# A change to a kernel

A Trainium2 kernel in raw Bass. Each change is traced through the code before it is run; then its result is given, and at the end why.

## The inputs

The reference program's inputs, by name, type and shape:

~~~text
x: float32 [16, 128, 256]
ctx_1024: float32 [16, 128, 256]
g_xattn: float32 [1]
g_ffn: float32 [1]
L0_xattn_wq: float32 [256, 256]
L0_xattn_bq: float32 [256]
L0_xattn_wk: float32 [256, 256]
L0_xattn_bk: float32 [256]
L0_xattn_wv: float32 [256, 256]
L0_xattn_bv: float32 [256]
L0_xattn_wo: float32 [256, 256]
L0_xattn_bo: float32 [256]
L0_ffn_ln_gamma: float32 [256]
L0_ffn_ln_beta: float32 [256]
L0_ffn_Wr: float32 [8, 256]
L0_ffn_W12: float32 [8, 2048, 256]
L0_ffn_W3: float32 [8, 256, 1024]
~~~

## The kernel

This version passes the check below. Parts that the changes do not touch are left out, as marked.

~~~python
from contextlib import ExitStack
import concourse.bass as bass
from concourse import mybir
F32 = mybir.dt.float32
F32R = mybir.dt.float32r
BF16 = mybir.dt.bfloat16
F16 = mybir.dt.float16
I32 = mybir.dt.int32
U32 = mybir.dt.uint32
ALU = mybir.AluOpType
ACT = mybir.ActivationFunctionType
AX_X = mybir.AxisListType.X
P = 128
SEQS, T, D = 16, 128, 256
H, HD = 16, 16
DC = D // P
SB = 2
XCUT = (0, 2, 6, 11, 16)
NSB = SEQS // SB
GH = 4
GPS = H // GH
NG = SB * GPS
E, K, FF = 8, 2, 1024
TOKENS = SEQS * T
CAP = -(-(-(-TOKENS * K * 5 // 4)) // E)
CT = CAP // P
ROW = D + E + 1
# ... lines 28 to 36 left out
CLAMP = 10000.0
# ... lines 38 to 40 left out
LATE = 1.0e6
def gated_block(nc, x, ctxT, gates, biases, wqT, wkT, wvT, woT, bo, gamma, beta, wrT, w12T, w3T, out):
    with ExitStack() as top:
        def sem(name):
            return top.enter_context(nc.semaphore(name))
        def sb(stack, name, shape, dt):
            return stack.enter_context(nc.sbuf_tensor(name, shape, dt))
        buf = nc.dram_tensor("expert_rows", (E * CAP, ROW), F32).ap()
        ident32 = sb(top, "ident32", [P, P], F32)
# ... lines 50 to 80 left out
        wr = sb(pa, "wr", [P, DC, E], F32)
# ... lines 82 to 88 left out
        tg = sb(pa, "tg", [P, 2], F32)
        identb = sb(pa, "identb", [P, P], BF16)
        causal = sb(pa, "causal", [P, GH, T], BF16)
        before = sb(pa, "before", [P, P], BF16)
        onesb = sb(pa, "onesb", [P, P], BF16)
        iota_i = sb(pa, "iota_i", [P, 3, E], I32)
        iota8 = sb(pa, "iota8", [P, E], F32)
        ebase = sb(pa, "ebase", [P, E], BF16)
        limit = sb(pa, "limit", [P, E], F32)
# ... lines 98 to 101 left out
        xr = [sb(pa, f"xr{i}", [P, SB, ROW], F32) for i in range(2)]
        xnT = sb(pa, "xnT", [P, DC, SB * T], F32)
        st2 = sb(pa, "st2", [P, SB, 6], F32)
        mv2 = sb(pa, "mv2", [P, SB, 2], F32)
        lnv = sb(pa, "lnv", [P, SB], F32)
        lnr = sb(pa, "lnr", [P, SB], F32)
        lgc = sb(pa, "lgc", [P, SB, E], F32)
        lgs = sb(pa, "lgs", [P, SB, E], F32)
        lex = sb(pa, "lex", [P, SB, E], F32)
        lsm = sb(pa, "lsm", [P, SB], F32)
        lse = sb(pa, "lse", [P, SB], F32)
        lrc = sb(pa, "lrc", [P, SB], F32)
        top8 = sb(pa, "top8", [P, SB, 8], F32)
        topi = sb(pa, "topi", [P, SB, 8], U32)
        pick = sb(pa, "pick", [P, K, SB, E], F32)
        member = sb(pa, "member", [P, SEQS, E], BF16)
        late = sb(pa, "late", [P, SB, E], F32)
        slot = sb(pa, "slot", [P, SB, E], F32)
        pslot = sb(pa, "pslot", [P, K, SB, E], F32)
# ... lines 121 to 127 left out
        slotu = [sb(pa, f"slotu{i}", [P, K * SB], U32) for i in range(2)]
# ... lines 129 to 142 left out
        bank = [top.enter_context(nc.psum_tensor(f"bank{i}", [P, 512], F32)) for i in range(8)]
        S, Tb, O = bank[0:2], bank[2:4], bank[4:6]
        Xo, Xp = bank[6], bank[7]
# ... lines 146 to 165 left out
        pe_s, dve_max, act_exp = (sem(n) for n in ("pe_s", "dve_max", "act_exp"))
        pe_t, act_hi, dve_lo, pe_pv, dve_os, dve_rec, dve_on = (sem(n) for n in ("pe_t", "act_hi", "dve_lo", "pe_pv", "dve_os", "dve_rec", "dve_on"))
        pe_oT, act_oT, pe_y, dve_x2 = (sem(n) for n in ("pe_oT", "act_oT", "pe_y", "dve_x2"))
        dve_st2, dve_mv2, pool_rs2, pool_xg, pool_xr, dve_xg, dve_xr, pool_tok = (sem(n) for n in (
            "dve_st2", "dve_mv2", "pool_rs2", "pool_xg", "pool_xr", "dve_xg", "dve_xr", "pool_tok"))
        pe_x2T, act_x2T, pe_lg, dve_lg, dve_r, dve_c, act_ex = (sem(n) for n in ("pe_x2T", "act_x2T", "pe_lg", "dve_lg", "dve_r", "dve_c", "act_ex"))
        pool_sent = sem("pool_sent")
        dve_lgs, dve_mem, dve_wp, pe_rk, dve_rk, dve_idx = (sem(n) for n in ("dve_lgs", "dve_mem", "dve_wp", "pe_rk", "dve_rk", "dve_idx"))
        scattered = [sem(f"scattered{i}") for i in range(2)]
# ... lines 175 to 178 left out
        dve_passed, pool_passed = sem("dve_passed"), sem("pool_passed")
        pe_out, dve_ysc = sem("pe_out"), sem("dve_ysc")
        added, added2, expert_added = sem("added"), sem("added2"), sem("expert_added")
        xrows = x.rearrange("(i p) d -> p i d", p=P)
        xv = x_all[:, :].rearrange("p (i d) -> p i d", d=D)
        R_CHAIN = 3
        C_CHAIN = 3
        R_SLOT = 3
        PIECES = 12
# ... lines 188 to 193 stand in the diff
        @block.sync
        def _(sp):
            def load_x(s):
                a, b = XCUT[s], XCUT[s + 1]
                sp.dma_start(xv[:, a:b, :], xrows[:, a:b, :]).then_inc(ld_x[s], 16)
            def load_w(dst, src, done):
                sp.dma_start(dst[:, :, :], src.rearrange("(c p) o -> p c o", p=P)).then_inc(done, 16)
            def load_ctx(n, par):
                sp.dma_start(cT[par][:, :, :], ctxT[:, bass.ds(n * SB * T, SB * T)].rearrange("(c p) t -> p c t", p=P))\
# ... lines 203 to 213 left out
            load_w(wr, wrT, ld_wr)
# ... lines 215 to 222 left out
            def pad(experts):
                for e in experts:
                    sp.dma_start(buf[e * CAP:(e + 1) * CAP, :].rearrange("(j p) w -> p j w", p=P),
# ... lines 226 to 233 left out
            def store_x2(n):
                sp.wait_ge(dve_x2, SB * n + SB)
                sp.dma_start(out[0:TOKENS, :].rearrange("(i p) d -> p i d", p=P)[:, bass.ds(n * SB, SB), :],
                             x_all[:, bass.ds(n * SB * D, SB * D)].rearrange("p (i d) -> p i d", d=D)).then_inc(st_x2, 16)
            def turn(n, par):
                sp.wait_ge(pe_k, n - 1)
                load_ctx(n, par)
                if isinstance(n, int) and n == 2:
                    pad(range(E // 2, E))
                    sp.dma_start(out[TOKENS:TOKENS + CAP, :].rearrange("(j p) d -> p j d", p=P),
                                 zrow[:, :].unsqueeze(1).to_broadcast([P, CT, D])).then_inc(ld_pad, 16)
# ... lines 245 to 275 left out
            for s in range(2):
                sp.wait_ge(scattered[s], 16 * K * SEQS // 2)
            for (o, w), done in zip(CHUNKS, (ld_rows[0], ld_rows_rest)):
# ... lines 279 to 281 left out
                sp.dma_start(rows[0][:, o // P:(o + w) // P, :], buf[o:o + w, :].rearrange("(c p) w -> p c w", p=P)).then_inc(done, 16)
# ... lines 283 to 296 left out
        def _(pool):
# ... lines 298 to 302 left out
            pool.memset(ident32[:, :], 0.0).then_inc(const_mem, 1)
            pool.memset(identb[:, :], 0.0).then_inc(const_mem, 1)
            pool.memset(causal[:, :, :], 0.0).then_inc(const_mem, 1)
            pool.memset(before[:, :], 1.0).then_inc(const_mem, 1)
# ... lines 307 to 311 left out
            pool.iota(iota_i[:, 2, :], pattern=[[CAP, E]], base=CAP, channel_multiplier=0).then_inc(const_mem, 1)
# ... lines 313 to 322 left out
            pool.affine_select(out=causal[:, :, :], in_=causal[:, :, :], compare_op=ALU.is_ge, fill=NEG, base=0,
                               pattern=[[0, GH], [-1, T]], channel_multiplier=1).then_inc(const_ok, 1)
# ... lines 325 to 328 left out
            pool.tensor_scalar(bq4[:, :], bqkv[:, 0, :], HD ** -0.5, None, ALU.mult).then_inc(bias_ok, 1)
            pool.memset(onesb[:, :], 1.0).then_inc(const_ok, 1)
# ... lines 331 to 335 left out
            pool.tensor_copy(iota8[:, :], iota_i[:, 0, :]).then_inc(const_ok, 1)
            pool.tensor_copy(ebase[:, :], iota_i[:, 1, :]).then_inc(const_ok, 1)
            pool.tensor_copy(limit[:, :], iota_i[:, 2, :]).then_inc(const_ok, 1)
# ... lines 339 to 345 left out
            def values_rest(n, par):
                pool.wait_ge(act_v1, n + 1)
                pool.tensor_tensor(vr[:, :, :].rearrange(vh, d=HD), vf[:, :, :].rearrange(vh, d=HD), V3[par][:, :, :, 0:HD], ALU.subtract)\
                    .then_inc(pool_vr, 1)
            def values_third(n, par):
                pool.wait_ge(act_v2, n + 1)
                pool.tensor_tensor(V3[par][:, :, :, 2 * HD:3 * HD], vr[:, :, :].rearrange(vh, d=HD), V3[par][:, :, :, HD:2 * HD], ALU.subtract)\
                    .then_inc(pool_v3, 1)
            def residual(n, par, prev1):
                if prev1:
                    pool.wait_ge(dve_x2, SB * n - SB)
                pool.tensor_tensor(xbo[par][:, :, :], x_all[:, bass.ds(n * SB * D, SB * D)].rearrange("p (i d) -> p i d", d=D),
                                   tbo[:, :].unsqueeze(1).to_broadcast([P, SB, D]), ALU.add).then_inc(pool_xbo, 1)
            def normalize_inputs(n):
                pool.wait_ge(pe_xT, n)
                seqs = bass.ds(n * SB, SB)
                pool.tensor_tensor(xn1[:, :, :], x_all[:, bass.ds(n * SB * D, SB * D)].rearrange("p (i d) -> p i d", d=D),
                                   mv_all[:, seqs, 0].unsqueeze(2).to_broadcast([P, SB, D]), ALU.subtract).then_inc(pool_xc, 1)
                pool.wait_ge(pool_xc, n - 1)
                pool.tensor_tensor(xn1[:, :, :], xn1[:, :, :], rs_all[:, seqs].unsqueeze(2).to_broadcast([P, SB, D]), ALU.mult)\
                    .then_inc(pool_xn1, 1)
            def norm2(m, j):
                i = SB * m + j
                pool.wait_ge(dve_mv2, i + 1).then_inc(pool_passed, 1)
                pool.tensor_scalar(lnv[:, j:j + 1], mv2[:, j, 1:2], 1.0 + EPS, EPS * EPS, ALU.mult, ALU.add).then_inc(pool_rs2, 1)
                pool.wait_ge(pool_rs2, 2 * i + 1)
                pool.tensor_tensor(lnr[:, j:j + 1], lnv[:, j:j + 1], mhalf[:, 0:1], ALU.pow).then_inc(pool_rs2, 1)
            def normalize2(m, mpar, j, reuse):
                i = SB * m + j
                if j == 0 and reuse is not None:
                    pool.wait_ge(scattered[mpar], 16 * K * SB * reuse)
                r = xr[mpar][:, j, 0:D]
                pool.tensor_tensor(r, x_tile(i), mv2[:, j, 0:1].to_broadcast([P, D]), ALU.subtract).then_inc(pool_xg, 1)
                pool.wait_ge(pool_rs2, 2 * i + 2)
                pool.wait_ge(pool_xg, 3 * i + 1)
                pool.tensor_tensor(r, r, lnr[:, j:j + 1].to_broadcast([P, D]), ALU.mult).then_inc(pool_xg, 1)
                pool.wait_ge(pool_xg, 3 * i + 2)
                pool.tensor_tensor(r, r, gab[:, :], ALU.mult).then_inc(pool_xg, 1)
# ... lines 384 to 402 stand in the diff
                if prev1:
                    norm2(n - 1, 0)
                    if cur:
                        normalize2(n - 1, 1 - par, 0, reuse)
                if nxt2:
                    normalize_inputs(n + 2)
# ... lines 409 to 411 left out
                if prev1:
                    norm2(n - 1, 1)
                    if cur:
                        normalize2(n - 1, 1 - par, 1, reuse)
                if prev2 and cur:
                    token_numbers(n - 2, par)
                    dispatch(n - 2, par)
            pool.wait_ge(dve_bo, 1)
            pool.wait_ge(gates_ok, 1)
            then(pool.tensor_scalar(tbo[:, :], bob[:, :], tg[:, 0:1], None, ALU.mult))
# ... lines 422 to 429 left out
            body(2, 0, True, True, True, True, True, None)
            body(3, 1, True, True, True, True, True, 1)
            for i in range(2, NSB // 2 - 1):
                body(2 * i, 0, True, True, True, True, True, i - 1)
                body(2 * i + 1, 1, True, True, True, True, True, i)
            body(NSB - 2, 0, True, True, True, True, False, NSB // 2 - 2)
# ... lines 436 to 445 stand in the diff
            flags = pool.value_load(flag[0:1, 0:1], min_val=0, max_val=2 ** E - 1)
            def add_tile(e, par, c, done):
                pool.wait_ge(dve_ysc, CT * e + c + 1).then_inc(pool_passed, 1)
                pool.indirect_dma_start(out=out, out_offset=bass.IndirectOffsetOnAxis(rows[par][:, c, D + E:ROW].bitcast(U32), 0),
                                        in_=ysc[par][:, c, :], in_offset=None, bounds_check=TOKENS + CAP - 1,
                                        oob_is_err=True, compute_op=ALU.add).then_inc(done, 16)
            def add_rows(e, par):
                for c in range(CT0):
                    add_tile(e, par, c, added)
                before_e = pool.value_load(past[0:1, bass.ds(e, 1)], min_val=0, max_val=E - 1)
                with pool.If(more_rows(flags, e)):
                    for c in range(CT0, CT):
                        add_tile(e, par, c, added2)
                    pool.wait_ge(added, 16 * CT0 * (e + 1)).then_inc(pool_passed, 1)
# ... lines 460 to 464 left out
            with pool.Fori(1, E // 2) as i:
                add_rows(2 * i, 0)
                add_rows(2 * i + 1, 1)
            pool.wait_ge(expert_added, E)
        @block.scalar
# ... lines 470 to 481 stand in the diff
            def queries(n, par, bank):
                act.wait_ge(pe_q, n + 1)
                for t in range(DC):
                    act.activation(q2[par][:, 0, t, :], bank[:, t * SB * T:(t + 1) * SB * T], ACT.Identity, bias=bq4[:, t:t + 1])\
                       .then_inc(act_qh, 1)
            def keys(n, bank):
# ... lines 488 to 491 left out
                for t in range(DC):
                    act.activation(k2[:, 0, t, :], bank[:, t * SB * T:(t + 1) * SB * T], ACT.Identity, bias=bqkv[:, 1, t:t + 1])\
                       .then_inc(act_kh, 1)
            def values(n, bank):
# ... lines 496 to 498 left out
                act.activation(vf[:, :, :], bank[:, :].rearrange("p (b d) -> p b d", d=D), ACT.Copy).then_inc(act_vf, 1)
            def values1(n, par):
# ... lines 501 to 503 left out
                act.activation(V3[par][:, :, :, 0:HD], vf[:, :, :].rearrange("p b (h d) -> p b h d", d=HD), ACT.Copy).then_inc(act_v1, 1)
            def values2(n, par):
                act.wait_ge(pool_vr, n + 1)
                act.activation(V3[par][:, :, :, HD:2 * HD], vr[:, :, :].rearrange("p b (h d) -> p b h d", d=HD), ACT.Copy).then_inc(act_v2, 1)
            def output_columns(i, bank):
                act.wait_ge(pe_oT, i + 1)
                act.activation(oT[:, :, :], bank[:, 0:D].rearrange("p (c t) -> p c t", c=DC), ACT.Copy).then_inc(act_oT, 1)
            def exps(G, g, early):
                act.wait_ge(dve_max, G + 1)
                if not early:
                    act.wait_ge(pe_t, G - 1)
                for h in range(GH):
                    ins = act.activation(p32[g % 2][:, h, :], S[g % 2][:, h * T:(h + 1) * T], ACT.Exp, bias=nm[g % 2][:, h:h + 1])
                ins.then_inc(act_exp, 1)
            def high_probs(G, g, early):
                act.wait_ge(pe_t, G + 1)
                if not early:
                    act.wait_ge(pe_pv, G - 1)
                act.activation(pT[g % 2][:, 0, :, :], Tb[g % 2][:, :].rearrange("p (h t) -> p h t", h=GH), ACT.Copy, scale=PSCALE).then_inc(act_hi, 1)
            def body(n, par, prev1, prev2, cur, nxt):
                for g in range(NG):
                    G = NG * n + g
# ... lines 526 to 539 left out
                    if g == 1 and nxt:
                        keys(n + 1, Xp)
# ... lines 542 to 544 left out
                    elif g == 4 and nxt:
                        queries(n + 1, 1 - par, Xp)
# ... lines 547 to 549 left out
            act.activation(tg[:, :], gate[:, :], ACT.Tanh).then_inc(gates_ok, 1)
            act.wait_ge(ld_b, 16)
            act.wait_ge(ident_ok, 1)
            act.activation(kM[0][:, 1, :, :].rearrange("p h (a t) -> p (h a) t", t=P),
                           ident32[:, :].unsqueeze(1).to_broadcast([P, 2 * H, P]), ACT.Copy, scale=0.0).then_inc(km_zero[0], 1)
            keys(0, K0)
            input_columns(0)
            values(0, Xo)
# ... lines 558 to 560 left out
            act.activation(kM[1][:, 1, :, :].rearrange("p h (a t) -> p (h a) t", t=P),
                           ident32[:, :].unsqueeze(1).to_broadcast([P, 2 * H, P]), ACT.Copy, scale=0.0).then_inc(km_zero[1], 1)
# ... lines 563 to 568 left out
            body(NSB - 2, 0, True, True, True, True)
            body(NSB - 1, 1, True, True, True, False)
            for g in range(2):
                high_probs(NG * NSB - 2 + g, g, False)
                if g == 0:
                    output_columns(SEQS - 2, Xp)
# ... lines 575 to 582 stand in the diff
                                   if (pp_ + kk) % 2 == s and (pp_, kk) <= (par, k))
            def high(i, par, q12):
                k, q = q12 // 4, q12 % 4
                s = (par + k) % 2
                if q == 0:
                    act.wait_ge(ld_st[s], 16 * stage_uses(i, par, k))
                act.activation(Wh[par][:, k, q * QW:(q + 1) * QW], stage[s][:, q * QW:(q + 1) * QW], ACT.Copy)\
                    .then_inc(act_wh, 1)
            def rows_high(e, par, a):
# ... lines 592 to 594 left out
                act.activation(bXh[par][:, d, o:o + w], Xc[a % 2][:, 0:w], ACT.Copy).then_inc(act_bh, 1)
            def hidden_high(e, j):
# ... lines 597 to 599 left out
                act.activation(hH[c][:, f, :], hF[j % 2][:, 0:w], ACT.Copy).then_inc(act_hh, 1)
            act.activation(first_silu[:, :], ident32[:, 0:1], ACT.Silu)
# ... lines 602 to 655 left out
        def _(dve):
# ... lines 657 to 664 left out
            def normalize_inputs(n):
                if not (isinstance(n, int) and n == 0):
                    dve.wait_ge(pe_xT, n)
                for j in range(SB):
                    i = SB * n + j
                    dve.tensor_scalar(xn1[:, j, :], x_tile(i), mv_all[:, bass.ds(i, 1), 0], rs_all[:, bass.ds(i, 1)],
                                      ALU.subtract, ALU.mult).then_inc(dve_xn1, 1)
            def stats2(m, j):
                i = SB * m + j
# ... lines 674 to 757 stand in the diff
                   .then_inc(dve_max, 1)
            def low_probs(G, g):
                dve.wait_ge(act_hi, G + 1)
                dve.scalar_tensor_tensor(pT[g % 2][:, 1, :, :], Tb[g % 2][:, :].rearrange("p (h t) -> p h t", h=GH), PSCALE,
                                         pT[g % 2][:, 0, :, :], ALU.mult, ALU.subtract).then_inc(dve_lo, 1)
            def heads_out(kk, k, early):
                ob = O[k % 2][:, 0:8 * VW].rearrange("p (h w) -> p h w", w=VW)
# ... lines 765 to 767 left out
                dve.tensor_reduce(osum[:, :, :], ob[:, :, 0:3 * HD].rearrange("p h (c d) -> p h d c", d=HD), AX_X, ALU.add)\
                   .then_inc(dve_os, 1)
                dve.reciprocal(orec[k % 2], ob[:, :, 3 * HD]).then_inc(dve_rec, 1)
# ... lines 771 to 773 left out
            def heads_scale(kk, k, seq_before):
                if k % 2 == 0 and seq_before is not None:
                    dve.wait_ge(pe_oT, seq_before + 1)
                dve.tensor_tensor(oN[:, (k % 2) * P:(k % 2 + 1) * P].rearrange("p (h d) -> p h d", d=HD), osum[:, :, :],
                                  orec[k % 2].unsqueeze(2).to_broadcast([P, 8, HD]), ALU.mult).then_inc(dve_on, 1)
            def gated(n, par, b, bank):
# ... lines 780 to 782 left out
                dve.scalar_tensor_tensor(x_tile(i), bank[:, 0:D], tg[:, 0:1], xbo[par][:, b, :], ALU.mult, ALU.add).then_inc(dve_x2, 1)
            def keys_low(n, bank):
                dve.wait_ge(act_kh, DC * (n + 1))
                for t in range(DC):
                    ins = dve.scalar_tensor_tensor(k2[:, 1, t, :], bank[:, t * SB * T:(t + 1) * SB * T], bqkv[:, 1, t:t + 1],
                                                   k2[:, 0, t, :].bitcast(F32), ALU.add, ALU.subtract)
# ... lines 789 to 795 left out
            def body(half, par, prev1, prev2, prev3, cur, nxt):
                n = 2 * half + par
                HPS = 2 * SB
                for g in range(NG):
                    G = NG * n + g
# ... lines 801 to 844 left out
            def zero_keys(par, part, half):
                dve.tensor_scalar(kM[par][:, part, half * H // 2:(half + 1) * H // 2, :].rearrange("p h (a t) -> p (h a) t", t=P),
                                  ident32[:, :].unsqueeze(1).to_broadcast([P, H, P]), 0.0, None, ALU.mult).then_inc(km_zero[par], 1)
# ... lines 848 to 864 left out
            dve.tensor_tensor(bob[:, :], bob[:, :], Tb[0][:, 0:D], ALU.add).then_inc(dve_bo, 1)
# ... lines 866 to 873 left out
                body(i, 1, True, True, True, True, True)
            body(NSB // 2 - 1, 0, True, True, True, True, True)
            body(NSB // 2 - 1, 1, True, True, True, True, False)
            halves = 2 * SEQS
            low_probs(NG * NSB - 2, 0)
            heads_out(halves - 2, 2, False)
# ... lines 880 to 901 stand in the diff
            dve.tensor_tensor(many_e[:, :], many[:, :], two_e[:, :], ALU.mult).then_inc(dve_cnt, 1)
            dve.wait_ge(dve_cnt, 2)
            dve.tensor_reduce(flagf[:, :], many_e[:, :], AX_X, ALU.add).then_inc(dve_cnt, 1)
            dve.wait_ge(dve_cnt, 3)
            dve.tensor_copy(flag[:, :], flagf[:, :]).then_inc(flag_ok, 1)
            dve.tensor_tensor(many_l[:, :, :], many[:, :].unsqueeze(1).to_broadcast([P, E, E]), lower[:, :, :], ALU.mult).then_inc(dve_cnt, 1)
            dve.wait_ge(dve_cnt, 4)
            dve.tensor_reduce(pastf[:, :], many_l[:, :, :], AX_X, ALU.add).then_inc(dve_cnt, 1)
# ... lines 910 to 915 left out
            def low(i, par, q12):
# ... lines 917 to 922 left out
                dve.tensor_tensor(Wl[par][:, k, cols], stage[s][:, cols], Wh[par][:, k, cols].bitcast(F32), ALU.subtract)\
                   .then_inc(dve_wl, 1)
            def rows_low(e, par, a):
# ... lines 926 to 928 left out
                dve.tensor_tensor(bXl[par][:, d, o:o + w], Xc[a % 2][:, 0:w], bXh[par][:, d, o:o + w].bitcast(F32), ALU.subtract)\
# ... lines 930 to 937 left out
            def steps(i, par, c, last, first):
                e = 2 * i + par
                w = CHUNKS[c][1]
                for f in range(FT + 1):
                    j = c * FT + f
                    if f < FT:
# ... lines 944 to 947 left out
                        dve.tensor_tensor(hF[j % 2][:, 0:w], sil[j % 2][:, 0:w], Ub[j % 2][:, 0:w], ALU.mult).then_inc(dve_h, 1)
# ... lines 949 to 1002 left out
        def _(pe):
            def input_columns(n, first, second):
                if first or second:
# ... lines 1006 to 1010 left out
                for c in range(DC):
                    for j in range(SB):
                        ins = nc.tensor.transpose(Xp[:, (c * SB + j) * T:(c * SB + j + 1) * T], xn1[:, j, c * P:(c + 1) * P], ident32[:, :])
                ins.then_inc(pe_xT, 1)
            def queries(n, bank):
                pe.wait_ge(act_xT, n + 1)
                for t in range(DC):
                    for c in range(DC):
                        ins = nc.tensor.matmul(bank[:, t * SB * T:(t + 1) * SB * T], wq[:, c, t * P:(t + 1) * P], xT[:, c, :],
                                               start=(c == 0), stop=(c == DC - 1))
                ins.then_inc(pe_q, 1)
            def keys(n, par, bank, use):
                pe.wait_ge(ld_ctx[par], 16 * use)
                if bank is Xp:
                    pe.wait_ge(act_vf, n + 1)
                for t in range(DC):
                    for c in range(DC):
                        ins = nc.tensor.matmul(bank[:, t * SB * T:(t + 1) * SB * T], wk[:, c, t * P:(t + 1) * P], cT[par][:, c, :],
                                               start=(c == 0), stop=(c == DC - 1))
                ins.then_inc(pe_k, 1)
            def values(n, par, bank):
                if bank is Xp:
                    pe.wait_ge(ld_ctx[par], 16 * (n // 2 + 1))
                    pe.wait_ge(dve_ql, n)
                for b in range(SB):
                    for c in range(DC):
# ... lines 1037 to 1068 stand in the diff
                    pe.wait_ge(dve_ql, n + 1)
                if g < 2:
                    pe.wait_ge(ld_km[g], KM * (n + 1))
                if not early:
                    pe.wait_ge(act_exp, G - 1)
                nc.tensor.matmul(S[g % 2][:, :], identb[:, :], causal[:, :, :], start=True, stop=False)
                for sq, sk in ((0, 0), (0, 1), (1, 0)):
                    ins = nc.tensor.matmul(S[g % 2][:, :], q2[par][:, sq, hq // 2, b * T:(b + 1) * T],
                                           kM[par][:, sk, GH * hq:GH * hq + GH, b * T:(b + 1) * T],
                                           start=False, stop=(sq == 1))
                ins.then_inc(pe_s, 1)
            def prob_columns(G, g, early):
                pe.wait_ge(act_exp, G + 1)
                if isinstance(G, int) and G == 0:
                    pe.wait_ge(dve_bo, 1)
                if not early:
                    pe.wait_ge(dve_lo, G - 1)
                for h in range(GH):
                    ins = nc.tensor.transpose(Tb[g % 2][:, h * T:(h + 1) * T], p32[g % 2][:, h, :], ident32[:, :])
                ins.then_inc(pe_t, 1)
            def weigh_values(G, g, n, par, early):
# ... lines 1090 to 1094 left out
                pe.wait_ge(dve_lo, G + 1)
                for h in range(GH):
                    o = ((g % 2) * GH + h) * VW
                    for s in range(2):
                        ins = nc.tensor.matmul(O[k % 2][:, o:o + VW], pT[g % 2][:, s, h, :], V3[par][:, b, GH * hq + h, :],
# ... lines 1100 to 1106 left out
            def project_out(i, bank):
                pe.wait_ge(act_oT, i + 1)
                for c in range(DC):
                    ins = nc.tensor.matmul(bank[:, 0:D], oT[:, c, :], wo[:, c, :], start=(c == 0), stop=(c == DC - 1))
                ins.then_inc(pe_y, 1)
            def body(n, par, prev1, prev2, prev3, cur, nxt, use):
                for g in range(NG):
                    G = NG * n + g
# ... lines 1115 to 1127 left out
                    elif g == 2 and prev2:
                        pe.wait_ge(dve_x2, SB * (n - 1) + 1)
# ... lines 1130 to 1132 left out
                    elif g == 4 and prev1:
                        if prev2:
                            pe.wait_ge(dve_lg, n - 1)
                        else:
                            pe.wait_ge(dve_x2, SB * (n - 1) + 1)
# ... lines 1138 to 1146 left out
                    if g == 0 and prev1:
                        if prev3:
                            pe.wait_ge(dve_rk, R_SLOT * (n - 3) + 2)
                        elif prev2:
                            pe.wait_ge(dve_x2, SB * (n - 1))
# ... lines 1152 to 1154 left out
                    if g == 7 and prev2:
                        pe.wait_ge(dve_x2, SB * n)
                        ranks(n - 2, Xo)
            def keep_running(bank, n):
                for _ in range(n):
                    nc.tensor.transpose(bank[:, 0:P], ident32[:, :], ident32[:, :])
# ... lines 1161 to 1165 left out
            values(0, 0, Xo)
# ... lines 1167 to 1170 left out
            for c in range(DC):
                ins = nc.tensor.matmul(Tb[0][:, 0:D], bqkv[:, 2, c:c + 1].to_broadcast([P, P]), wo[:, c, :], start=(c == 0), stop=(c == DC - 1))
            ins.then_inc(pe_bo, 1)
            pe.wait_ge(const_ok, CONSTS)
            keep_running(Tb[1], 28)
# ... lines 1176 to 1185 left out
            first, second = SEQS - 2, SEQS - 1
            G = NG * NSB
            prob_columns(G - 2, 0, False)
            pe.wait_ge(act_vf, NSB)
            output_columns(first, Xp)
            weigh_values(G - 3, NG - 3, NSB - 1, 1, False)
            prob_columns(G - 1, 1, False)
            project_out(first, Xp)
            weigh_values(G - 2, NG - 2, NSB - 1, 1, False)
            pe.wait_ge(dve_rk, R_SLOT * (NSB - 3) + 2)
            x2_columns(NSB - 2, 0, Xo)
            weigh_values(G - 1, NG - 1, NSB - 1, 1, False)
# ... lines 1198 to 1213 stand in the diff
            def rows_columns(e, par, use, a):
                if a == 0:
                    pe.wait_ge(ld_rows[par], 16 * use)
                c, d = a // 2, a % 2
                o, w = CHUNKS[c]
                if isinstance(e, int) and e == 0 and a < 2:
# ... lines 1220 to 1222 left out
                for t in range(w // P):
                    ins = nc.tensor.transpose(Xc[a % 2][:, t * P:(t + 1) * P], rows[par][:, o // P + t, d * P:(d + 1) * P], ident32[:, :])
# ... lines 1225 to 1230 left out
            for s in range(2):
                pe.wait_ge(scattered[s], 16 * K * SEQS // 2)
            keep_running(O[0], 22)
            for a in range(2):
                rows_columns(0, 0, 1, a)
            keep_running(O[0], 10)
# ... lines 1237 to 1330 left out
~~~

## The check

Each version is built for the chip and then run in the instruction-level simulator with its race detector on. The run must end, and the outputs must be finite and agree with the reference within bounds. A version can fail by a data race, a semaphore race, a deadlock, NaN or inf, wrong values, a read of memory that it has not written, or a refusal by the build. The simulator fills memory that was never written with NaN and refuses most reads of bytes that still belong to an earlier tile. The race detector takes semaphore waits and drains, with what follows from them, as order. Queue order serves between TensorE's matmuls and transposes, except in the row-tile case below; on another engine it does not order a compute instruction's write after an earlier compute instruction's read, whatever the distance. It also counts as data races, when nothing orders them, two engines on one PSUM bank and 32-partition quadrant, reads included; two matmuls from different row tiles of one tiling mode into one bank and quadrant; and two Pool instructions in which different Q7 cores both read or both write the same 16 partitions, the cores being counted from each operand's start partition. A wait on an engine's compute instruction covers its earlier compute instructions. Most reads of SBUF or PSUM bytes last written under another tensor's name are refused, padding included.

## Change 1, to the kernel above

~~~diff
--- before.py
+++ after.py
@@ -188,6 +188,8 @@
         QW = UNIT // 4
         def more_rows(flags, e):
             return ((flags >> e) & 1) > 0
+        def turn_of(m, one):
+            return (m, 0, SB) if one is None else (m + one, one, one + 1)
         def x_tile(i):
             return x_all[:, bass.ds(i * D, D)]
         block = top.enter_context(nc.Block())
@@ -384,19 +386,22 @@
                 pool.wait_ge(pool_xg, 3 * i + 3)
                 pool.tensor_tensor(r, r, beb[:, :], ALU.add).then_inc(pool_xr, 1)
             def token_numbers(m, mpar):
-                if isinstance(m, int) and m == NSB - 1:
-                    pool.wait_ge(dve_xr, SB).then_inc(pool_passed, 1)
                 pool.tensor_copy(xr[mpar][:, :, D + E:ROW].bitcast(I32), tokid[:, bass.ds(m * SB, SB)].unsqueeze(2)).then_inc(pool_tok, 1)
-            def dispatch(m, mpar):
+            def rows_known(m, one):
                 pool.wait_ge(pool_tok, m + 1).then_inc(pool_passed, 1)
-                pool.wait_ge(dve_wp, m + 1).then_inc(pool_passed, 1)
-                pool.wait_ge(dve_idx, m + 1).then_inc(pool_passed, 1)
+                pool.wait_ge(dve_wp, turn_of(m, one)[0] + 1).then_inc(pool_passed, 1)
+                pool.wait_ge(dve_idx, turn_of(m, one)[0] + 1).then_inc(pool_passed, 1)
+            def scatter(mpar, r, j):
+                c = r * SB + j
+                pool.indirect_dma_start(out=buf, out_offset=bass.IndirectOffsetOnAxis(slotu[mpar][:, c:c + 1], 0),
+                                        in_=xr[mpar][:, j, :], in_offset=None, bounds_check=E * CAP - 1,
+                                        oob_is_err=False).then_inc(scattered[mpar], 16)
+            def dispatch(m, mpar, one=None):
+                s, j0, j1 = turn_of(m, one)
+                rows_known(m, one)
                 for r in range(K):
-                    for j in range(SB):
-                        c = r * SB + j
-                        pool.indirect_dma_start(out=buf, out_offset=bass.IndirectOffsetOnAxis(slotu[mpar][:, c:c + 1], 0),
-                                                in_=xr[mpar][:, j, :], in_offset=None, bounds_check=E * CAP - 1,
-                                                oob_is_err=False).then_inc(scattered[mpar], 16)
+                    for j in range(j0, j1):
+                        scatter(mpar, r, j)
             def body(n, par, prev1, prev2, cur, nxt, nxt2, reuse):
                 if cur:
                     residual(n, par, prev1)
@@ -436,10 +441,16 @@
             body(NSB - 1, 1, True, True, True, False, False, NSB // 2 - 1)
             token_numbers(NSB - 2, 0)
             norm2(NSB - 1, 0)
+            normalize2(NSB - 1, 1, 0, (NSB - 1) // 2)
+            token_numbers(NSB - 1, 1)
+            rows_known(NSB - 2, None)
+            scatter(0, 0, 0)
             norm2(NSB - 1, 1)
-            token_numbers(NSB - 1, 1)
-            dispatch(NSB - 2, 0)
-            dispatch(NSB - 1, 1)
+            scatter(0, 0, 1)
+            for j in range(SB):
+                scatter(0, 1, j)
+            dispatch(NSB - 1, 1, 0)
+            dispatch(NSB - 1, 1, 1)
             pool.memset(lnv[:, :], 1.0).then_inc(pool_sent, 1)
             pool.wait_ge(st_x2, 16 * NSB)
             pool.wait_ge(flag_ok, 2)
@@ -470,12 +481,15 @@
         def _(act):
             act.dma_start(gate[:, :], gates.partition_broadcast(P)).then_inc(ld_g, 16)
             act.dma_start(bqkv[:, :, :], biases).then_inc(ld_b, 16)
-            def exps_of_logits(m):
-                act.wait_ge(dve_lgs, m + 1)
-                act.activation(lex[:, :, :], lgs[:, :, :], ACT.Exp).then_inc(act_ex, 1)
-            def x2_columns(m, bank):
-                act.wait_ge(pe_x2T, m + 1)
-                act.activation(xnT[:, :, :], bank[:, :].rearrange("p (c t) -> p c t", c=DC), ACT.Copy).then_inc(act_x2T, 1)
+            def exps_of_logits(m, one=None):
+                s, j0, j1 = turn_of(m, one)
+                act.wait_ge(dve_lgs, s + 1)
+                act.activation(lex[:, j0:j1, :], lgs[:, j0:j1, :], ACT.Exp).then_inc(act_ex, 1)
+            def x2_columns(m, bank, one=None):
+                s, j0, j1 = turn_of(m, one)
+                act.wait_ge(pe_x2T, s + 1)
+                act.activation(xnT[:, :, j0 * T:j1 * T], bank[:, 0:DC * (j1 - j0) * T].rearrange("p (c t) -> p c t", c=DC), ACT.Copy)\
+                   .then_inc(act_x2T, 1)
             def input_columns(n):
                 act.wait_ge(pe_xT, n + 1)
                 act.activation(xT[:, :, :], Xp[:, :].rearrange("p (c t) -> p c t", c=DC), ACT.Copy, scale=HD ** -0.5).then_inc(act_xT, 1)
@@ -575,8 +589,9 @@
             x2_columns(NSB - 2, Xo)
             output_columns(SEQS - 1, Xp)
             exps_of_logits(NSB - 2)
-            x2_columns(NSB - 1, Xp)
-            exps_of_logits(NSB - 1)
+            for one, bk in ((0, S[0]), (1, S[1])):
+                x2_columns(NSB - 1, bk, one)
+                exps_of_logits(NSB - 1, one)
             def stage_uses(i, par, k):
                 s = (par + k) % 2
                 return 3 * i + sum(1 for pp_, kk in ((0, 0), (0, 1), (0, 2), (1, 0), (1, 1), (1, 2))
@@ -674,84 +689,98 @@
                 dve.wait_ge(dve_x2, i + 1)
                 dve.bn_stats(st2[:, j, :], x_tile(i)).then_inc(dve_st2, 1)
                 dve.wait_ge(dve_st2, i + 1).then_inc(dve_passed, 1)
+                if i >= SB:
+                    dve.wait_ge(pool_xg, 3 * (i - SB) + 1)
                 dve.bn_aggr(mv2[:, j, :], st2[:, j, :]).then_inc(dve_mv2, 1)
-            def normalize2(j):
-                m, mpar = NSB - 1, (NSB - 1) % 2
+            def last_normalize2():
+                m, mpar, j = NSB - 1, (NSB - 1) % 2, SB - 1
                 i = SB * m + j
                 dve.wait_ge(pool_rs2, 2 * i + 2)
-                if j == 0:
-                    dve.wait_ge(scattered[mpar], 16 * K * SB * (m // 2))
+                dve.wait_ge(scattered[mpar], 16 * K * SB * (m // 2))
                 r = xr[mpar][:, j, 0:D]
                 dve.scalar_tensor_tensor(r, x_tile(i), mv2[:, j, 0:1], gab[:, :], ALU.subtract, ALU.mult).then_inc(dve_xg, 1)
-                dve.wait_ge(dve_xg, j + 1)
+                dve.wait_ge(dve_xg, 1)
                 dve.scalar_tensor_tensor(r, r, lnr[:, j:j + 1], beb[:, :], ALU.mult, ALU.add).then_inc(dve_xr, 1)
-            def clip_logits(m, bank):
-                dve.wait_ge(pe_lg, m + 1)
-                dve.tensor_scalar(lgc[:, :, :], bank[:, 0:SB * E].rearrange("p (j e) -> p j e", e=E), -CLAMP, CLAMP, ALU.max, ALU.min)\
+            def clip_logits(m, bank, one=None):
+                s, a, b = turn_of(m, one)
+                dve.wait_ge(pe_lg, s + 1)
+                dve.tensor_scalar(lgc[:, a:b, :], bank[:, 0:(b - a) * E].rearrange("p (j e) -> p j e", e=E), -CLAMP, CLAMP, ALU.max, ALU.min)\
                    .then_inc(dve_lg, 1)
-            def sort_logits(m):
-                dve.wait_ge(dve_lg, m + 1).then_inc(dve_passed, 1)
-                for j in range(SB):
+            def sort_logits(m, one=None):
+                s, a, b = turn_of(m, one)
+                dve.wait_ge(dve_lg, s + 1).then_inc(dve_passed, 1)
+                for j in range(a, b):
                     ins = dve.max(top8[:, j, :], lgc[:, j, :])
                 ins.then_inc(dve_c, 1)
-            def shift_logits(m):
-                dve.wait_ge(dve_c, C_CHAIN * m + 1)
-                dve.tensor_tensor(lgs[:, :, :], lgc[:, :, :], top8[:, :, 0:1].to_broadcast([P, SB, E]), ALU.subtract)\
+            def shift_logits(m, one=None):
+                s, a, b = turn_of(m, one)
+                dve.wait_ge(dve_c, C_CHAIN * s + 1)
+                dve.tensor_tensor(lgs[:, a:b, :], lgc[:, a:b, :], top8[:, a:b, 0:1].to_broadcast([P, b - a, E]), ALU.subtract)\
                    .then_inc(dve_lgs, 1)
-            def sum_exps(m):
-                dve.wait_ge(act_ex, m + 1)
-                dve.tensor_reduce(lsm[:, :], lex[:, :, :], AX_X, ALU.add).then_inc(dve_r, 1)
-            def guard_sum(m):
-                dve.wait_ge(dve_r, R_CHAIN * m + 1)
-                dve.tensor_scalar(lse[:, :], lsm[:, :], 1e-12, None, ALU.add).then_inc(dve_r, 1)
-            def invert_sum(m):
-                dve.wait_ge(dve_r, R_CHAIN * m + 2)
-                dve.reciprocal(lrc[:, :], lse[:, :]).then_inc(dve_r, 1)
-            def sort_experts(m):
-                dve.wait_ge(dve_c, C_CHAIN * m + 1).then_inc(dve_passed, 1)
-                for j in range(SB):
+            def sum_exps(m, one=None):
+                s, a, b = turn_of(m, one)
+                dve.wait_ge(act_ex, s + 1)
+                dve.tensor_reduce(lsm[:, a:b], lex[:, a:b, :], AX_X, ALU.add).then_inc(dve_r, 1)
+            def guard_sum(m, one=None):
+                s, a, b = turn_of(m, one)
+                dve.wait_ge(dve_r, R_CHAIN * s + 1)
+                dve.tensor_scalar(lse[:, a:b], lsm[:, a:b], 1e-12, None, ALU.add).then_inc(dve_r, 1)
+            def invert_sum(m, one=None):
+                s, a, b = turn_of(m, one)
+                dve.wait_ge(dve_r, R_CHAIN * s + 2)
+                dve.reciprocal(lrc[:, a:b], lse[:, a:b]).then_inc(dve_r, 1)
+            def sort_experts(m, one=None):
+                s, a, b = turn_of(m, one)
+                dve.wait_ge(dve_c, C_CHAIN * s + 1).then_inc(dve_passed, 1)
+                for j in range(a, b):
                     ins = dve.max_index(topi[:, j, :], top8[:, j, :], lgc[:, j, :])
                 ins.then_inc(dve_c, 1)
-            def pick_experts(m):
-                dve.wait_ge(dve_c, C_CHAIN * m + 2)
-                dve.tensor_tensor(pick[:, :, :, :], iota8[:, :].unsqueeze(1).unsqueeze(1).to_broadcast([P, K, SB, E]),
-                                  topi[:, :, 0:K].rearrange("p j r -> p r j").unsqueeze(3).to_broadcast([P, K, SB, E]), ALU.is_equal).then_inc(dve_c, 1)
-            def members(m):
-                dve.wait_ge(dve_c, C_CHAIN * m + 3)
-                dve.tensor_tensor(member[:, SB * m:SB * (m + 1), :], pick[:, 0, :, :], pick[:, 1, :, :], ALU.add).then_inc(dve_mem, 1)
-            def gate_columns(m, mpar):
-                dve.wait_ge(dve_r, R_CHAIN * m + 3)
-                dve.scalar_tensor_tensor(xr[mpar][:, :, D:D + E], lex[:, :, :], tg[:, 1:2], lrc[:, :].unsqueeze(2).to_broadcast([P, SB, E]),
-                                         ALU.mult, ALU.mult).then_inc(dve_wp, 1)
-            def shifted_logits(m, bank):
-                clip_logits(m, bank)
-                sort_logits(m)
-                shift_logits(m)
-            def all_probs(m, mpar):
-                sum_exps(m)
-                guard_sum(m)
-                invert_sum(m)
-                gate_columns(m, mpar)
-            def choose_experts(m):
-                sort_experts(m)
-                pick_experts(m)
-                members(m)
-            def slots(m, mpar, bank, probs_between=False):
-                dve.wait_ge(pe_rk, m + 1)
-                rk = bank[:, 0:SB * E].rearrange("p (j e) -> p j e", e=E)
-                dve.tensor_tensor(late[:, :, :], rk, limit[:, :].unsqueeze(1).to_broadcast([P, SB, E]), ALU.is_ge).then_inc(dve_rk, 1)
+            def pick_experts(m, one=None):
+                s, a, b = turn_of(m, one)
+                dve.wait_ge(dve_c, C_CHAIN * s + 2)
+                dve.tensor_tensor(pick[:, :, a:b, :], iota8[:, :].unsqueeze(1).unsqueeze(1).to_broadcast([P, K, b - a, E]),
+                                  topi[:, a:b, 0:K].rearrange("p j r -> p r j").unsqueeze(3).to_broadcast([P, K, b - a, E]), ALU.is_equal)\
+                   .then_inc(dve_c, 1)
+            def members(m, one=None):
+                s, a, b = turn_of(m, one)
+                dve.wait_ge(dve_c, C_CHAIN * s + 3)
+                dve.tensor_tensor(member[:, SB * m + a:SB * m + b, :], pick[:, 0, a:b, :], pick[:, 1, a:b, :], ALU.add).then_inc(dve_mem, 1)
+            def gate_columns(m, mpar, one=None):
+                s, a, b = turn_of(m, one)
+                dve.wait_ge(dve_r, R_CHAIN * s + 3)
+                dve.scalar_tensor_tensor(xr[mpar][:, a:b, D:D + E], lex[:, a:b, :], tg[:, 1:2],
+                                         lrc[:, a:b].unsqueeze(2).to_broadcast([P, b - a, E]), ALU.mult, ALU.mult).then_inc(dve_wp, 1)
+            def shifted_logits(m, bank, one=None):
+                clip_logits(m, bank, one)
+                sort_logits(m, one)
+                shift_logits(m, one)
+            def all_probs(m, mpar, one=None):
+                sum_exps(m, one)
+                guard_sum(m, one)
+                invert_sum(m, one)
+                gate_columns(m, mpar, one)
+            def choose_experts(m, one=None):
+                sort_experts(m, one)
+                pick_experts(m, one)
+                members(m, one)
+            def slots(m, mpar, bank, one=None, probs_between=False):
+                s, a, b = turn_of(m, one)
+                dve.wait_ge(pe_rk, s + 1)
+                rk = bank[:, 0:(b - a) * E].rearrange("p (j e) -> p j e", e=E)
+                dve.tensor_tensor(late[:, a:b, :], rk, limit[:, :].unsqueeze(1).to_broadcast([P, b - a, E]), ALU.is_ge).then_inc(dve_rk, 1)
                 if probs_between:
-                    invert_sum(m)
-                dve.wait_ge(dve_rk, R_SLOT * m + 1)
-                dve.scalar_tensor_tensor(slot[:, :, :], late[:, :, :], LATE, rk, ALU.mult, ALU.add).then_inc(dve_rk, 1)
-                dve.wait_ge(dve_rk, R_SLOT * m + 2)
-                dve.tensor_tensor(pslot[:, :, :, :], pick[:, :, :, :], slot[:, :, :].unsqueeze(1).to_broadcast([P, K, SB, E]), ALU.mult)\
+                    invert_sum(m, one)
+                dve.wait_ge(dve_rk, R_SLOT * s + 1)
+                dve.scalar_tensor_tensor(slot[:, a:b, :], late[:, a:b, :], LATE, rk, ALU.mult, ALU.add).then_inc(dve_rk, 1)
+                dve.wait_ge(dve_rk, R_SLOT * s + 2)
+                dve.tensor_tensor(pslot[:, :, a:b, :], pick[:, :, a:b, :], slot[:, a:b, :].unsqueeze(1).to_broadcast([P, K, b - a, E]), ALU.mult)\
                    .then_inc(dve_rk, 1)
                 if probs_between:
-                    gate_columns(m, mpar)
-                dve.wait_ge(dve_rk, R_SLOT * m + 3)
+                    gate_columns(m, mpar, one)
+                dve.wait_ge(dve_rk, R_SLOT * s + 3)
                 with nc.allow_low_precision(reason="whole numbers, one of the eight summands is not zero"):
-                    dve.tensor_reduce(slotu[mpar][:, :].rearrange("p (r j) -> p r j", j=SB), pslot[:, :, :, :], AX_X, ALU.add).then_inc(dve_idx, 1)
+                    dve.tensor_reduce(slotu[mpar][:, :].rearrange("p (r j) -> p r j", j=SB)[:, :, a:b], pslot[:, :, a:b, :], AX_X, ALU.add)\
+                       .then_inc(dve_idx, 1)
             def largest(G, g):
                 dve.wait_ge(pe_s, G + 1)
                 dve.tensor_reduce(nm[g % 2][:, :], S[g % 2][:, :].rearrange("p (h t) -> p h t", t=T), AX_X, ALU.max, negate=True)\
@@ -880,22 +909,25 @@
             heads_scale(halves - 2, 2, SEQS - 2)
             low_probs(NG * NSB - 1, 1)
             gated(NSB - 1, 1, 0, Xp)
+            stats2(NSB - 1, 0)
             heads_out(halves - 1, 3, False)
             heads_scale(halves - 1, 3, None)
-            stats2(NSB - 1, 0)
             shifted_logits(NSB - 2, Xo)
             choose_experts(NSB - 2)
+            all_probs(NSB - 2, 0)
+            slots(NSB - 2, 0, Xo)
             gated(NSB - 1, 1, 1, Xp)
             stats2(NSB - 1, 1)
-            normalize2(0)
-            normalize2(1)
-            all_probs(NSB - 2, 0)
-            slots(NSB - 2, 0, Xo)
-            shifted_logits(NSB - 1, Xp)
-            choose_experts(NSB - 1)
-            sum_exps(NSB - 1)
-            guard_sum(NSB - 1)
-            slots(NSB - 1, 1, Xp, True)
+            last_normalize2()
+            shifted_logits(NSB - 1, S[0], 0)
+            choose_experts(NSB - 1, 0)
+            all_probs(NSB - 1, 1, 0)
+            slots(NSB - 1, 1, S[0], 0)
+            shifted_logits(NSB - 1, S[1], 1)
+            choose_experts(NSB - 1, 1)
+            sum_exps(NSB - 1, 1)
+            guard_sum(NSB - 1, 1)
+            slots(NSB - 1, 1, S[1], 1, True)
             dve.wait_ge(pe_cnt, 1)
             dve.tensor_scalar(many[:, :], Xo[:, 0:E], float(CHUNKS[0][1]), None, ALU.is_gt).then_inc(dve_cnt, 1)
             dve.wait_ge(dve_cnt, 1)
@@ -1037,32 +1069,36 @@
                         ins = nc.tensor.matmul(bank[:, b * D:(b + 1) * D], cT[par][:, c, b * T:(b + 1) * T], wv[:, c, :],
                                                start=(c == 0), stop=(c == DC - 1))
                 ins.then_inc(pe_v, 1)
-            def x2_columns(m, mpar, bank):
-                if isinstance(m, int) and m == NSB - 1:
-                    pe.wait_ge(dve_xr, SB)
+            def x2_columns(m, mpar, bank, one=None):
+                s, j0, j1 = turn_of(m, one)
+                if one == 1:
+                    pe.wait_ge(dve_xr, 1)
                 else:
-                    pe.wait_ge(pool_xr, SB * m + SB)
+                    pe.wait_ge(pool_xr, SB * m + j1)
                 for c in range(DC):
-                    for j in range(SB):
-                        ins = nc.tensor.transpose(bank[:, (c * SB + j) * T:(c * SB + j + 1) * T], xr[mpar][:, j, c * P:(c + 1) * P], ident32[:, :])
+                    for j in range(j0, j1):
+                        k = c * (j1 - j0) + j - j0
+                        ins = nc.tensor.transpose(bank[:, k * T:(k + 1) * T], xr[mpar][:, j, c * P:(c + 1) * P], ident32[:, :])
                 ins.then_inc(pe_x2T, 1)
-            def logits(m, bank):
-                pe.wait_ge(act_x2T, m + 1)
-                for j in range(SB):
+            def logits(m, bank, one=None):
+                s, j0, j1 = turn_of(m, one)
+                pe.wait_ge(act_x2T, s + 1)
+                for j in range(j0, j1):
                     for c in range(DC):
-                        ins = nc.tensor.matmul(bank[:, j * E:(j + 1) * E], xnT[:, c, j * T:(j + 1) * T], wr[:, c, :],
+                        ins = nc.tensor.matmul(bank[:, (j - j0) * E:(j - j0 + 1) * E], xnT[:, c, j * T:(j + 1) * T], wr[:, c, :],
                                                start=(c == 0), stop=(c == DC - 1))
                 ins.then_inc(pe_lg, 1)
-            def ranks(m, bank):
-                first = SB * m
-                rk = bank[:, 0:SB * E].rearrange("p (j e) -> p j e", e=E)
-                nc.tensor.matmul(rk, onesb[:, :], ebase[:, :].unsqueeze(1).to_broadcast([P, SB, E]), start=True, stop=False)
+            def ranks(m, bank, one=None):
+                s, j0, j1 = turn_of(m, one)
+                w, first = j1 - j0, SB * m + j0
+                rk = bank[:, 0:w * E].rearrange("p (j e) -> p j e", e=E)
+                nc.tensor.matmul(rk, onesb[:, :], ebase[:, :].unsqueeze(1).to_broadcast([P, w, E]), start=True, stop=False)
                 for j in range(first):
-                    nc.tensor.matmul(rk, onesb[:, :], member[:, j, :].unsqueeze(1).to_broadcast([P, SB, E]), start=False, stop=False)
-                pe.wait_ge(dve_mem, m + 1)
-                for j in range(1, SB):
-                    nc.tensor.matmul(rk[:, j:SB, :], onesb[:, :], member[:, first:first + SB - j, :], start=False, stop=False)
-                nc.tensor.matmul(rk, before[:, :], member[:, first:first + SB, :], start=False, stop=True).then_inc(pe_rk, 1)
+                    nc.tensor.matmul(rk, onesb[:, :], member[:, j, :].unsqueeze(1).to_broadcast([P, w, E]), start=False, stop=False)
+                pe.wait_ge(dve_mem, s + 1)
+                for j in range(1, w):
+                    nc.tensor.matmul(rk[:, j:w, :], onesb[:, :], member[:, first:first + w - j, :], start=False, stop=False)
+                nc.tensor.matmul(rk, before[:, :], member[:, first:first + w, :], start=False, stop=True).then_inc(pe_rk, 1)
             def scores(G, g, n, par, early):
                 b, hq = g // GPS, g % GPS
                 if g == 0:
@@ -1198,16 +1234,18 @@
             logits(NSB - 2, Xo)
             pe.wait_ge(dve_x2, first + 1)
             output_columns(second, Xp)
-            project_out(second, Xp)
             pe.wait_ge(dve_lg, NSB - 1)
             ranks(NSB - 2, Xo)
-            keep_running(O[0], 22)
-            pe.wait_ge(dve_x2, second + 1)
-            x2_columns(NSB - 1, 1, Xp)
-            logits(NSB - 1, Xp)
-            pe.wait_ge(dve_lg, NSB)
-            ranks(NSB - 1, Xp)
-            pe.wait_ge(dve_idx, NSB)
+            project_out(second, Xp)
+            for one, bk in ((0, S[0]), (1, S[1])):
+                pe.wait_ge(act_exp, G - 1 + one)
+                x2_columns(NSB - 1, 1, bk, one)
+                logits(NSB - 1, bk, one)
+                if one == 0:
+                    keep_running(O[0], 8)
+                pe.wait_ge(dve_lg, NSB + one)
+                ranks(NSB - 1, bk, one)
+            pe.wait_ge(dve_idx, NSB + 1)
             for j in range(SEQS):
                 ins = nc.tensor.matmul(Xo[:, 0:E], onesb[:, :], member[:, j, :], start=(j == 0), stop=(j == SEQS - 1))
             ins.then_inc(pe_cnt, 1)
~~~

### Trace

1. The hunks, in order.
 - `turn_of(m, one)` returns (semaphore turn, first tile, end tile).
 - Pool: `token_numbers` loses its `dve_xr` wait. `dispatch` is split into `rows_known` and `scatter`. The tail now runs `normalize2(NSB - 1, 1, 0, 3)` on Pool.
 - ACT: `exps_of_logits` and `x2_columns` take half turns, and the last turn uses S[0] and S[1].
 - DVE: `stats2` gains a `pool_xg` wait. `last_normalize2` handles one tile. The routing helpers are sliced a:b, `slots` gains `one`, and the tail is reordered.
 - PE: `x2_columns`, `logits` and `ranks` are halved. The tail moves to S[0]/S[1], drops the `dve_x2` wait of `second + 1`, and the count waits for `dve_idx` 9.

2. Turn numbers. NSB = 8, SB = 2. Old turns give s = 0..6 with (0, 2). The last block gives (7, 0, 1) and (8, 1, 2). `dve_r`, `dve_c` and `dve_rk` each rise by 3 per turn, so turn 7 runs 21 to 24 and turn 8 runs 24 to 27, matching `R_CHAIN * s + 1..3`. `dve_idx`, `dve_wp`, `dve_mem`, `dve_lg`, `dve_lgs`, `act_ex`, `pe_lg`, `pe_rk`, `pe_x2T` and `act_x2T` all end at 9. The count's `pe.wait_ge(dve_idx, NSB + 1)` asks for 9, so the whole numbering agrees.

3. Scatter counts. Even parity: m = 0, 2, 4, 6, four DMAs each, 4·4·16 = 256; the tail issues (0,0), then (0,1), then (1,0), (1,1), each once. Odd parity: 192 after m = 5, then two dispatches of K = 2, giving 256. SP and PE wait for 16·2·8 = 256, which is exactly reached.

4. Could the new `stats2` wait deadlock? It asks `pool_xg >= 3*(i-2)+1`, the first operation of `normalize2` two tiles earlier. For i = 2 that is 1, from Pool body 1; for a middle i = 8 it is 19, from `normalize2(3, ., 0)` in Pool body 4; for i = 14 it is 37 and for i = 15 it is 40, both from Pool body 7. PE's `dve_x2` waits place the gating of block n-1 in body n, while `normalize2(n-2)` sits in Pool body n-1, ahead of that body's `dispatch(n-3)`. Pool must first finish `dispatch(n-4)`, whose slots PE already requires (`dve_rk`, `R_SLOT*(n-3)+2`, at g 0) before body n goes on. No cycle appears. The test `i >= SB` needs integers; `member[:, SB * m:...]` and `range(first)` already need them.

5. Does moving `stats2(7, 0)` before block 6's routing overwrite `mv2[:, 0]` under a Pool reader? Pool reads it in `norm2(6, 0)` and in the first subtraction of `normalize2(6, 0)`, which raises `pool_xg` to 37. `bn_aggr` waits for 37, and that completion covers the earlier `norm2`. For j = 1 the value 40 does the same.

6. Pool's own scratch. `norm2(7, 0)` writes `lnr[:, 0:1]` after `pool_rs2` 29, which covers the multiply of tile 12 that read it. `normalize2(7, 1, 0, 3)` waits `scattered[1]` at 16·2·2·3 = 192, the end of m = 5, before touching `xr[1]`. Then `pool_xg` goes 43, 44, 45 and `pool_xr` becomes 15, which PE awaits as `SB * 7 + 1`. The removed `dve_xr` wait protected the token column; now the 192 wait on the same Pool queue precedes `token_numbers(7, 1)`. Closed.

7. DVE's half. `last_normalize2` waits `pool_rs2` 32 and `scattered[1]` 192. 32 comes from `norm2(7, 1)`, behind `rows_known(6)` and one scatter. `rows_known(6)` needs `dve_wp` 7 and `dve_idx` 7, both from `slots(6)` and `all_probs(6)`, now ahead of `gated(7, 1, 1)` on DVE. Is that circular through PE? `ranks(6)` is issued before `project_out(second)` and needs `dve_mem` 7, which `choose_experts(6)` gives first. `act_ex` 7 follows ACT's `output_columns(15)`, whose `pe_oT` 16 PE issues before the ranks. No cycle.

8. S[0] and S[1]. G = 64. The last scores use S[0] for 62 and S[1] for 63. PE waits `act_exp` 63 and 64; those activations come after `dve_max`, so both readers are finished. Within a half: the transposes fill columns 0..255, ACT copies them, logits wait `act_x2T` 8 or 9, DVE clips after `pe_lg`, ranks wait `dve_lg` 8 or 9, and slots wait `pe_rk`. Each handover of the bank is ordered. While DVE reads ranks in S[0], PE writes S[1]. `keep_running(O[0], 8)` comes after `dve_lg` 7, hence after `heads_out`.

9. Is the dropped Xp wait needed? PE's last Xp write here is `project_out(second)`, before which `act_oT` 16 is awaited. The new block code no longer writes Xp. Count waits on `dve_idx` 9, which follows `gated(7, 1, 1)` on DVE, so later users printed after it are covered.

10. Reuse of DVE scratch from turn 6 to 7. `lgc` column 0: its last reader is `max_index(6)`, awaited by `pick_experts(6)`. `lgs`: ACT's read is awaited as `act_ex` 7. `lex`: ACT writes after `dve_lgs` 8, whose DVE instruction comes after `gate_columns(6)`. `lrc`: written after `dve_r` 23, covering that gate read. `pick`, `slot`, `pslot`: each write has an own-engine wait on a later instruction than the reader. Turn 8 uses the other column of each.

11. `xr[1]` and `slotu[1]` while tile 14 scatters: the DMA reads `xr[1][:, 0, :]` and columns 0 and 2; DVE writes tile 1 and columns 1 and 3. Disjoint bytes. Does Pool's own `pool_xr` result reach the DMA? `pool_xr` 15 is awaited by PE, which leads to `dve_idx` 8, awaited by `rows_known`. The Trainium skill's DMA page says a DMA's data has landed only at the full increment of 16, and the waits use full multiples.

12. Values and operands. Tile 14 ranks add members 0..13 plus `before`; tile 15 adds 0..14, with member 14 covered by `dve_mem` 8. The sliced reductions are [P, 2, 1, 8] into [P, 2, 1], and `lsm[:, a:b]` is [P, 1]; SBUF and PSUM operands stay on engines that may reach them, as the Trainium skill's PSUM page requires. The hidden body's calls to `slots` are not printed; no fault can be rested on them.

13. Forecast: no failing access was found. The riskiest new one is the early `bn_aggr` into `mv2[:, 0]`, closed by `dve.wait_ge(pool_xg, 3 * (i - SB) + 1)`; next is S[0]/S[1] reuse, closed by `pe.wait_ge(act_exp, G - 1 + one)`. A pass is expected.

Verdict before the run: it passes the check (chance of passing: 84 in 100).

### Result

The version passed the check.

## Why change 1 passed

A near version failed with a data race:

~~~text
RaceCondition: Single-core race (core 0)
WRITE(mv2) without proper synchronization with prior op READ(mv2) which is Pool instruction #194, but this WRITE is only synchronized with Pool instructions through #193.
Prior Instruction I-674 :  PL TensorScalarPtr out=[dt.float32@lnv_set:[[2, 128], [1, 1]]] in=[dt.float32@mv2_set+1:[[4, 128], [1, 1]], 1.00001, 0.00000000010000000000000002] op0=AluOpType.mult reverse0=False op1=AluOpType.add reverse1=False apply_transpose=False is_tensor_scalar_addr=False is_scalar_tensor_tensor=False is_tensor_tensor_scan=False negate_second_output=False  update:S[pool_rs2]++1
[cut]
~~~

From that version to this one (the hunks that bear on the fault; 2 others are left out):

~~~diff
--- before.py
+++ after.py
@@ -683,4 +690,6 @@
                 dve.bn_stats(st2[:, j, :], x_tile(i)).then_inc(dve_st2, 1)
                 dve.wait_ge(dve_st2, i + 1).then_inc(dve_passed, 1)
+                if i >= SB:
+                    dve.wait_ge(pool_xg, 3 * (i - SB) + 1)
                 dve.bn_aggr(mv2[:, j, :], st2[:, j, :]).then_inc(dve_mv2, 1)
             def last_normalize2():
~~~

The easiest place to break is `mv2[:, 0, :]`. `stats2(NSB - 1, 0)` now stands before `heads_out(halves - 1, 3, False)`, and its `bn_aggr` rewrites bytes that Pool reads for tile 12 in `norm2(NSB - 2, 0)` and in the first subtraction of `normalize2`.

The line that orders them is `dve.wait_ge(pool_xg, 3 * (i - SB) + 1)`. For i = 14 it asks for 37, the subtraction of tile 12, and by the check's rule that also covers the earlier `norm2` read. For i = 15 it asks for 40.

The near version lacks this wait. Its DVE tail is not printed, but the hunks left out are said not to bear on the fault, so it likely has the same order there. Its message names Pool's `lnv` instruction reading `mv2_set+1`, which is `norm2` with j = 0, as instruction #194, with DVE synchronized only through #193. The write is printed only as `WRITE(mv2)`, but `bn_aggr` is the only printed writer; likely it is the tail's, for tile 14.

Before the change the later position likely protected it: PE's `x2_columns(NSB - 2, 0, Xo)` awaits `pool_xr` 14 before `weigh_values(G - 1, ...)`, and `heads_out` likely awaits that result in its left-out lines.

The rule, that semaphore waits and drains, with what follows from them, are what orders these two engines, comes from the check's text, and the message is an instance of it. The architecture page likewise says the engines synchronize only through semaphores. A chip was not run.

The trace in hindsight. Step 5 decided it: it found the two Pool readers of `mv2` and closed them with 37 and 40, both recounted as right.

One false phrase, step 5: "moving `stats2(7, 0)` before block 6's routing". It already stood before `shifted_logits(NSB - 2, Xo)`; the move put it ahead of `heads_out(halves - 1, 3, False)`. The trace thus did not see what the old position gave.

The other counts hold: turns ending at 9, scatters of 256, `pool_rs2` 29 and 32, `act_exp` 63 and 64. Step 4's progress argument and step 12's remark on hidden `slots` calls rested partly on left-out lines; the pass settles both for the simulator.

To carry over. When a statistics step is moved earlier on its engine, check which intervening wait ordered its overwrite after another engine's reads of the previous tile in that slot, and whether a wait at the new place covers the last such read.
